# A change to a kernel

A Trainium2 kernel in raw Bass. Each change is traced through the code before it is run; then its result is given, and at the end why.

## The inputs

From the reference program:

~~~python
kernel_name = 'mk_macaron_d1_jaxref_r4_4d23a0'
_drawn_inputs = setup_inputs
def setup_inputs(seed: int=0):
    np.random.seed(seed)
    _w = jnp.asarray
    def _L0_attn_setup():
        import jax, jax.numpy as jnp
        import numpy as np
        EPS = 1e-08
        key = jax.random.key(seed)
        k0, k1, k2, k3 = jax.random.split(key, 4)
        B, S, D = (8, 512, 256)
        scale = 1.0 / np.sqrt(D)
        x = jax.random.normal(k0, (B, S, D), dtype=jnp.float32)
        Wq = jax.random.normal(k1, (D, D), dtype=jnp.float32) * scale
        Wk = jax.random.normal(k2, (D, D), dtype=jnp.float32) * scale
        Wv = jax.random.normal(k3, (D, D), dtype=jnp.float32) * scale
        return {'x': x, 'Wq': Wq, 'Wk': Wk, 'Wv': Wv}
    _L0_attn_in = _L0_attn_setup()
    def _L0_ffn_setup():
        import jax, jax.numpy as jnp
        import numpy as np
        D_MODEL = 256
        H_SHARED = 512
        H_ROUTED = 256
        N_EXPERTS = 8
        TOP_K = 2
        key = jax.random.key(seed)
        ks = jax.random.split(key, 8)
        B, T = (2, 512)
        sc_d = 1.0 / np.sqrt(D_MODEL)
        sc_hs = 1.0 / np.sqrt(H_SHARED)
        sc_hr = 1.0 / np.sqrt(H_ROUTED)
        return {'x': jax.random.normal(ks[0], (B, T, D_MODEL), dtype=jnp.float32), 'router_w': jax.random.normal(ks[1], (N_EXPERTS, D_MODEL), dtype=jnp.float32) * sc_d, 'router_bias': jnp.zeros((N_EXPERTS,), dtype=jnp.float32), 'sw1': jax.random.normal(ks[2], (D_MODEL, H_SHARED), dtype=jnp.float32) * sc_d, 'sw3': jax.random.normal(ks[3], (D_MODEL, H_SHARED), dtype=jnp.float32) * sc_d, 'sw2': jax.random.normal(ks[4], (H_SHARED, D_MODEL), dtype=jnp.float32) * sc_hs, 'ew1': jax.random.normal(ks[5], (N_EXPERTS, D_MODEL, H_ROUTED), dtype=jnp.float32) * sc_d, 'ew2': jax.random.normal(ks[6], (N_EXPERTS, H_ROUTED, D_MODEL), dtype=jnp.float32) * sc_hr}
    _L0_ffn_in = _L0_ffn_setup()
    _d = {'L0_attn_x': _L0_attn_in['x'], 'L0_attn_Wq': _L0_attn_in['Wq'], 'L0_attn_Wk': _L0_attn_in['Wk'], 'L0_attn_Wv': _L0_attn_in['Wv'], 'L0_ffn_router_w': _L0_ffn_in['router_w'], 'L0_ffn_router_bias': _L0_ffn_in['router_bias'], 'L0_ffn_sw1': _L0_ffn_in['sw1'], 'L0_ffn_sw3': _L0_ffn_in['sw3'], 'L0_ffn_sw2': _L0_ffn_in['sw2'], 'L0_ffn_ew1': _L0_ffn_in['ew1'], 'L0_ffn_ew2': _L0_ffn_in['ew2']}
    _x0 = _d['L0_attn_x']
    _d['L0_attn_x'] = jax.random.normal(jax.random.fold_in(jax.random.key(seed), 1), (8, 1024, 256), dtype=_x0.dtype)
    del _x0
    return _d
def setup_inputs(seed=0):
    import zlib
    import numpy as np
    out = dict(_drawn_inputs(seed))
    spreads = {'L0_ffn_router_bias': (0.0, 0.1)}
    factors = {}
    for name, (base, spread) in spreads.items():
        noise = np.random.default_rng([zlib.crc32(name.encode()), seed]).standard_normal(out[name].shape)
        drawn = base * np.exp(spread * noise) if base else spread * noise
        out[name] = jnp.asarray(drawn.astype(out[name].dtype))
    for name, factor in factors.items():
        out[name] = (out[name] * factor).astype(out[name].dtype)
    return out
~~~

## The kernel

This version passes the check below. Parts that the changes do not touch are left out, as marked.

~~~python
from contextlib import ExitStack
import numpy as np
import concourse.bass as bass
from concourse import mybir
F32 = mybir.dt.float32
F32R = mybir.dt.float32r
BF16 = mybir.dt.bfloat16
I32 = mybir.dt.int32
ALU = mybir.AluOpType
ACT = mybir.ActivationFunctionType
AX = mybir.AxisListType
P = 128
B, S, D = 8, 1024, 256
TOKENS = B * S
TILES = TOKENS // P
J = 4
CH = TILES // J
N = J * P
KD = D // P
FS = 512
M = FS // P
E, TOPK = 8, 2
HR = 256
BR = 2 * P
CAP = TOKENS + BR
ROW = D + 8
PAIRS = (TOPK * TOKENS + E * (BR - 1)) // BR
# ... lines 28 to 33 stand in the diff
NF = D // 2
HM = NF - 1
TINY = 1e-30
DVE_A, DVE_T, POOL_T, ACT_T = 86, 22, 20, 8
C_ID, C_TRI, C_ONE, C_RESE, C_RESJ = 0, 128, 256, 384, 416
C_BASE, C_STEP, C_COL, C_END = 448, 456, 464, 465
def constants():
# ... lines 41 to 62 left out
    tok = (TOPK * (p[:, None] + P * np.arange(TILES)[None, :])).astype(np.float32)
# ... lines 64 to 66 left out
    return {"c_main": c, "c_sign": sign, "c_fwd": fwd, "c_inv": inv, "c_tok": tok, "c_fill": fill}
class Tally:
    def __init__(self, eng, sem):
        self.eng, self.sem, self.n, self.reg = eng, sem, 0, 0
    def link(self, ins):
        self.n += 1
        ins.then_inc(self.sem, 1)
    def settle(self):
        self.eng.wait_ge(self.sem, self.reg + self.n)
# ... lines 76 to 90 left out
def inside(c, n):
    return not isinstance(c, int) or 0 <= c < n
def atleast(eng, sem, value):
    if not isinstance(value, int) or value > 0:
        eng.wait_ge(sem, value)
def build(nc, x, wq, wk, wv, rw, rb, sw1, sw3, sw2, ew1, ew2, c_main, c_fwd, c_inv, c_tok, c_fill, c_sign, out):
    ctx = ExitStack()
    with ctx:
        def sb(name, shape, dt):
            return ctx.enter_context(nc.sbuf_tensor(name, shape, dt))
        def sem(name):
            return ctx.enter_context(nc.semaphore(name))
        lists = nc.dram_tensor("lists", (E * CAP + SPARE, ROW), F32, kind="Internal").ap()
        results = nc.dram_tensor("results", (2 * TOKENS + 2 * SPARE, D), F32, kind="Internal").ap()
        X = sb("X", [P, TILES, D], F32)
        EW = {(w, h): sb(f"ew{w}_{h}", [P, E * KD * HR], F32R) for w in (1, 2) for h in "hl"}
        gates = sb("gates", [P, 2, TILES], F32)
        cst = sb("cst", [P, C_END], F32)
        tok = sb("tok", [P, TILES], F32)
        hist = sb("hist", [P, CH, E], F32)
        tri_b = sb("tri_b", [P, P], BF16)
        ones_b = sb("ones_b", [P, P], BF16)
        carry = sb("carry", [P, E], F32)
        table = sb("table", [1, 2 * PAIRS + E], I32)
        st = sb("st", [P, 2, J, 6], F32)
        mv = sb("mv", [P, 2, J, 2], F32)
        rstd = sb("rstd", [P, 2, J], F32)
        shift = sb("shift", [P, 2, J], F32)
        rstd_1 = sb("rstd_1", [P, TILES], F32)
        shift_a = sb("shift_a", [P, TILES], F32)
        plus_1 = sb("plus_1", [P, 2, J], F32)
        RW = {h: sb(f"rw{h}", [P, KD, E], F32R) for h in "hl"}
        neg_one = sb("neg_one", [P, J], F32)
        half_neg = sb("half_neg", [P, J], F32)
# ... lines 125 to 130 stand in the diff
        region_at = (nc.sbuf_base + 31) // 32 * 32
        region_size = (nc.sbuf_usable_end - region_at) // 32 * 32 - 32
        sb("region", [P, region_size], mybir.dt.uint8)
        cursor = {}
        def place(phase, name, shape, dt, at=None):
# ... lines 136 to 143 left out
        SW = {(w, h): place("a", f"sw{w}{h}", [P, 2 * FS], F32R) for w in (1, 3, 2) for h in "hl"}
        rows = place("a", "rows", [P, 2, J, ROW], F32)
        small = place("a", "small", [P, 14, J, E], F32)
        XT = {h: place("a", f"xt{h}", [P, 2, KD, N], F32R) for h in "hl"}
        gate_u = place("a", "gate_u", [P, 2, N], F32)
        sig_t = place("a", "sig_t", [E, N], F32)
        U = {h: place("a", f"u{h}", [P, M, N], F32R) for h in "hl"}
        tail_at = where["ul"] + 4 * M * N + 4 * 2 * J * (NF + 1) // 2
# ... lines 152 to 156 left out
        raw_sw = [{1: place("w", "raw_sw1", [P, 2 * FS], F32, where["rows"]),
                   3: place("w", "raw_sw3", [P, 2 * FS], F32, where["rows"] + 4 * 2 * FS),
                   2: place("w", "raw_sw2", [P, 2 * FS], F32, where["gate_u"])}]
        raw_sw.append({1: raw_sw[0][1], 3: raw_sw[0][3],
                       2: place("w", "raw_sw2_again", [P, 2 * FS], F32, where["rows"] + 2 * 4 * 2 * FS)})
# ... lines 162 to 172 left out
        at = [where["xth"] + (6 + i) * 4 * KD * HR for i in range(2)] + [where["sig_t"], where["ul"] + 4 * M * N]
# ... lines 174 to 180 left out
        SQ = place("t", "sq", [P, 2 * J, D], F32)
# ... lines 182 to 192 left out
        bank = ctx.enter_context(nc.psum_tensor("bank", [P, 8, 512], F32))
        def apart(eng):
            eng.sem_inc(s_passed, 1)
        s_passed = sem("passed")
        s_const, s_small, s_raw, s_raw_e = sem("const_in"), sem("small_ok"), sem("raw_in"), [sem("raw_e1"), sem("raw_e2")]
        s_whi, s_wlo, s_ehi, s_elo, s_rps = sem("w_hi"), sem("w_lo"), sem("e_hi"), sem("e_lo"), sem("router_w_ps")
        s_spare, s_mat, s_inv, s_mps, s_mhi, s_mlo = sem("spare_rows"), sem("mat_in"), sem("inv_in"), sem("mat_ps"), sem("mat_hi"), sem("mat_lo")
        s_x = [sem("x_in0"), sem("x_in1")]
        s_var, s_rstd = sem("var_ok"), sem("rstd_ok")
        s_xn, s_tps, s_xh, s_xl = sem("xn_ok"), sem("xt_ps"), sem("xt_h"), sem("xt_l")
        s_rt, s_rsig = sem("router_ps"), sem("router_sig")
        s_logit, s_prob, s_mask, s_rank, s_slot = (sem("logits"), sem("prob_ok"), sem("mask_ok"), sem("rank_ps"),
                                                   sem("slots_ok"))
# ... lines 206 to 211 stand in the diff
        s_bps, s_bh, s_bl, s_mm1, s_gelu = sem("xb_ps"), sem("xb_h"), sem("xb_l"), sem("h1_ps"), sem("gelu_ok")
        s_goal, s_w1h, s_w1l, s_hh, s_hl, s_yps, s_yok = sem("goal_ok"), sem("w1_h"), sem("w1_l"), sem("ht_h"), sem("ht_l"), sem("y_ps"), sem("y_ok")
        s_ysc = [sem(f"y_out{i}") for i in range(4)]
        s_yg, s_comb, s_txn, s_full, s_atp, s_ah, s_al = (sem("yg_in"), sem("combined"), sem("a_xn"), sem("shift_added"),
                                                         sem("a_xt_ps"), sem("a_xt_h"), sem("a_xt_l"))
        s_kps, s_vps, s_qps, s_cps, s_ptp = sem("k_ps"), sem("v_ps"), sem("q_ps"), sem("c_ps"), sem("p_t_ps")
        s_ksq, s_kev, s_ksum, s_root = sem("k_squares"), sem("k_out"), sem("k_sum"), sem("inverse")
        s_vused, s_kvd, s_px, s_cused = sem("v_used"), sem("kv_done"), sem("prefix_ok"), sem("c_used")
        s_qev, s_qsum = sem("q_out"), sem("q_sum")
        s_pc, s_p, s_ph, s_aps, s_aout = sem("p_sums"), sem("p_ok"), sem("p_h"), sem("a_ps"), sem("a_out")
        s_act = sem("act_chain")
        s_f = [sem(f"f_in{i}") for i in range(4)]
        s_fc, s_store = sem("f_combined"), sem("stored")
        s_dve, s_pool = sem("dve_chain"), sem("pool_chain")
# ... lines 226 to 231 left out
        def _(sp):
            sp.dma_start(cst[:], c_main).then_inc(s_const, 16)
            sp.dma_start(tok[:], c_tok).then_inc(s_const, 16)
            def shared_weights(layer):
                for w, src in ((1, sw1), (3, sw3), (2, sw2)):
                    k = KD if w != 2 else M
# ... lines 238 to 248 left out
            def load_x(c, par, half):
                atleast(sp, s_x[par], half * 16)
                sp.dma_start(X[:, bass.ds(c * J, J), :], x_d[:, bass.ds(c * J, J), :]).then_inc(s_x[par], 16)
            run_steps(sp, load_x, 0, 2, CH, CH, 2)
            def phase_b(layer):
                sp.wait_ge(s_ends, layer + 1)
                for e in range(E):
                    end = sp.value_load(table[0:1, 2 * PAIRS + e:2 * PAIRS + e + 1], min_val=e * CAP,
                                        max_val=e * CAP + TOKENS)
                    sp.dma_start(lists[bass.ds(end, BR), :], fill[e * BR:(e + 1) * BR, :]).then_inc(s_tail, 16)
# ... lines 259 to 261 left out
                for h in range(2):
                    sp.wait_ge(s_scat[h], J * 16 * CH * (layer + 1))
# ... lines 264 to 271 left out
                def last_part(n, slot, q):
# ... lines 273 to 278 left out
                    if inside(n - LOAD - 4, tiles):
                        sp.wait_ge(s_fc, n - (LOAD + 3) + EARLY * J * layer)
                        apart(sp)
                        if layer and slot == 3:
                            c = q - (LOAD // 4 + 1)
                            sp.dma_start(out_d[:, bass.ds(c * J, J), :], X[:, bass.ds(c * J, J), :]).then_inc(s_store, 16)
# ... lines 285 to 298 left out
            for c in range(EARLY, CH):
                atleast(sp, s_comb, c - EARLY)
# ... lines 301 to 307 left out
        def _(pool):
            ch = Tally(pool, s_pool)
            def rstd_of(q, count, chunk=None):
                pool.wait_ge(s_var, count)
                apart(pool)
                ch.link(pool.tensor_scalar(rstd[:, q, :], mv[:, q, :, 1], LN_EPS, 1.0, ALU.add, ALU.mult))
                ch.link(pool.tensor_tensor(shift[:, q, :], mv[:, q, :, 0], neg_one[:], ALU.mult))
# ... lines 315 to 317 left out
                if chunk is None:
                    pool.tensor_tensor(shift[:, q, :], shift[:, q, :], rstd[:, q, :], ALU.mult).then_inc(s_rstd, 1)
                else:
                    ch.link(pool.tensor_tensor(shift[:, q, :], shift[:, q, :], rstd[:, q, :], ALU.mult))
                    apart(pool)
                    ch.link(pool.tensor_scalar(plus_1[:, q, :], rstd[:, q, :], 1.0, 1.0, ALU.add, ALU.mult))
                    ch.settle()
                    apart(pool)
                    ch.link(pool.tensor_copy(rstd_1[:, bass.ds(chunk * J, J)], plus_1[:, q, :]))
                    pool.tensor_copy(shift_a[:, bass.ds(chunk * J, J)], shift[:, q, :]).then_inc(s_rstd, 1)
            def steps_a(layer):
                g0, v0 = CH * layer, 2 * CH * layer
                def step(s, par, half):
                    if inside(s + 3, CH):
                        rstd_of(1 - par, s + (v0 + 4))
# ... lines 333 to 342 stand in the diff
                                    apart(pool)
                                    ch.link(pool.tensor_scalar(number, number, 1.0, 1.0, ALU.add, ALU.mult))
                                ch.settle()
                                apart(pool)
                                for j in (2 * h, 2 * h + 1):
# ... lines 348 to 354 stand in the diff
                    pool.wait_ge(s_yok, n + (PAIRS * layer + 1))
                    apart(pool)
                    for blk in range(2):
                        pool.indirect_dma_start(
                            out=results,
                            out_offset=bass.IndirectOffsetOnAxis(ap=goal[:, u, blk:blk + 1], axis=0),
                            in_=YB[:, u % 4, blk, :], in_offset=None).then_inc(s_ysc[u % 4], 16)
                    if layer == 0 and isinstance(n, int) and n in (PAIRS - 5, PAIRS - 3):
# ... lines 363 to 368 left out
            def attention(s, par, half, meanwhile=None):
                prev, now, far = inside(s - 1, CH), inside(s, CH), inside(s + 2, CH)
                def power_sum(lo):
                    part = SQ[:, lo:lo + J]
                    return pool.tensor_tensor(part[:, :, 1:NF], part[:, :, 1:NF], part[:, :, NF + 1:], ALU.add)
                if now:
                    pool.wait_ge(s_ksq, s + 1)
                    power_sum(0).then_inc(s_ksum, 1)
                if prev:
                    pool.wait_ge(s_kvd, s)
                    atleast(pool, s_cps, s - 1)
                    if par == 1:
                        ch.link(pool.tensor_tensor(PX[:, 1, :], KV[:, 0, :], KV[:, 1, :], ALU.add))
                        ch.settle()
                        ch.link(pool.tensor_tensor(PX[:, 2, :], PX[:, 1, :], KV[:, 2, :], ALU.add))
                        ch.settle()
                        pool.tensor_tensor(PX[:, 3, :], PX[:, 2, :], KV[:, 3, :], ALU.add).then_inc(s_px, 1)
                    else:
                        ch.link(pool.tensor_tensor(PX[:, 0, :], PX[:, 3, :], KV[:, 0, :], ALU.add))
                        ch.settle()
                        ch.link(pool.tensor_tensor(PX[:, 1, :], PX[:, 0, :], KV[:, 1, :], ALU.add))
                        ch.settle()
                        pool.tensor_tensor(PX[:, 2, :], PX[:, 1, :], KV[:, 2, :], ALU.add).then_inc(s_px, 1)
# ... lines 392 to 398 left out
                if prev:
# ... lines 400 to 407 left out
                    pool.tensor_tensor(fq[:, :, hi], fq[:, :, hi], RB[:, J:, 1:NF], ALU.mult).then_inc(s_p, 1)
# ... lines 409 to 414 left out
        def _(act):
            def copy(o, i):
                return act.activation(o, i, ACT.Copy)
            def shared_weights(layer):
                act.wait_ge(s_raw, 128 + 48 * layer)
                for w in (1, 3, 2):
                    copy(SW[w, "h"][:], raw_sw[layer][w][:]).then_inc(s_whi, 1)
            def router_weights():
                act.wait_ge(s_rps, 1)
                copy(RW["h"][:], bank[:, 7, 0:KD * E].rearrange("p (k e) -> p k e", k=KD)).then_inc(s_whi, 1)
            def steps_a(layer):
                g0, v0 = CH * layer, 2 * CH * layer
                def sigmoid_gate(s, m):
                    n = s * M + (g0 * M + m)
                    act.wait_ge(s_hps, n + 1)
                    atleast(act, s_ul, n - 1)
                    act.activation(gate_u[:, m % 2, :], bank[:, 2 + 2 * (m % 2), :], ACT.Sigmoid).then_inc(s_sig, 1)
                def high_u(s, m):
                    n = s * M + (g0 * M + m)
                    act.wait_ge(s_u, n + 1)
                    if m == 0:
                        atleast(act, s_ops, s * 2 + 2 * g0)
                    copy(U["h"][:, m, :], gate_u[:, m % 2, :]).then_inc(s_uh, 1)
                def step(s, par, half):
                    now, nxt, far = inside(s, CH), inside(s + 1, CH), inside(s + 2, CH)
                    if now:
                        high_u(s, 0)
                        high_u(s, 1)
                        sigmoid_gate(s, 2)
                    if nxt:
                        act.wait_ge(s_rt, s + (g0 + 2))
                        atleast(act, s_logit, s + (g0 + 1))
                        act.activation(sig_t[:], bank[0:E, 6, :], ACT.Sigmoid).then_inc(s_rsig, 1)
# ... lines 448 to 453 stand in the diff
                        copy(prob[:].rearrange("p j e -> p (j e)"), bank[:, 7, 0:J * E]).then_inc(s_prob, 1)
                    if far:
                        act.wait_ge(s_rstd, s + (v0 + 3))
                        for h in range(2):
                            atleast(act, s_scat[h], s * 64 + 64 * (g0 + 1) if now else 64 * g0)
                        for j in range(J):
                            ins = act.activation(rows[:, par, j, 0:D],
                                                 X[:, bass.ds((s + 2) * J + j, 1), :].rearrange("p a d -> p (a d)"),
                                                 ACT.Identity, bias=shift[:, par, j:j + 1], scale=rstd[:, par, j:j + 1])
                        ins.then_inc(s_xn, 1)
                    if now:
                        high_u(s, 3)
                    if nxt:
                        sigmoid_gate(s + 1, 0)
                        sigmoid_gate(s + 1, 1)
# ... lines 469 to 474 stand in the diff
            def expert_weights():
                for w in (1, 2):
                    act.wait_ge(s_raw_e[w - 1], 16)
                    raw = raw_ew[w][:].rearrange("p e k n -> p (e k n)")
                    for i in range(0, E * KD * HR, 1024):
                        copy(EW[w, "h"][:, i:i + 1024], raw[:, i:i + 1024]).then_inc(s_ehi, 1)
            def phase_b(layer):
                p0 = PAIRS * layer
                def rows_high(s, u):
                    act.wait_ge(s_bps, s + (p0 + 3))
                    atleast(act, s_mm1, s + (p0 - 1))
                    copy(XBT["h"][:, (u + 2) % 4].rearrange("p k b t -> p (k b t)"),
                         bank[:, 1 - u % 2, :]).then_inc(s_bh, 1)
                def weight_high(s, u):
                    e = act.value_load(table[0:1, bass.ds(s + (PAIRS + 2), 1)], min_val=0, max_val=E - 1)
                    atleast(act, s_mm1, s + p0)
                    copy(W1["h"][:, (u + 2) % 3], EW[1, "h"][:].rearrange("p (e n) -> p e n", e=E)[:, bass.ds(e, 1), :]
                         .rearrange("p a n -> p (a n)")).then_inc(s_w1h, 1)
                def step(s, u, q):
                    par = u % 2
                    if isinstance(s, int) and s < 0:
                        weight_high(s, u)
                        rows_high(s, u)
                    elif inside(s + 2, PAIRS):
                        rows_high(s, u)
                        weight_high(s, u)
                    if inside(s, PAIRS):
                        act.wait_ge(s_mm1, s + (p0 + 1))
                        atleast(act, s_hl, s + (p0 - 1))
                        act.activation(HB[:, par], bank[:, 2 + par, :], ACT.Gelu).then_inc(s_gelu, 1)
                        act.wait_ge(s_gelu, s + (p0 + 1))
                        atleast(act, s_yps, s + (p0 - 3))
                        copy(HT["h"][:, u % 4].rearrange("p m t -> p (m t)"), HB[:, par]).then_inc(s_hh, 1)
                    if layer == 0 and isinstance(s, int) and s == PAIRS - 2:
# ... lines 509 to 512 left out
                    if layer and inside(s - SHIFT, TILES):
                        if isinstance(s, int) and s == SHIFT:
                            act.wait_ge(s_xout, 4 * CH)
                        xt = X[:, bass.ds(s - SHIFT, 1), :].rearrange("p a d -> p (a d)")
                        act.activation(xt, xt, ACT.Identity,
                                       bias=shift_a[:, bass.ds(s - SHIFT, 1)]).then_inc(s_full, 1)
                act.wait_ge(s_table, layer + 1)
                act.wait_ge(s_hps, M * CH * (layer + 1))
# ... lines 521 to 528 left out
            def attention(s, par, half):
                prev, now, nxt, far = inside(s - 1, CH), inside(s, CH), inside(s + 1, CH), inside(s + 2, CH)
                part = slice(0 if now else J, 2 * J if prev else J)
                power, inverse = SQ[:, part, 0:NF + 1], RB[:, part]
                kq_ps = bank[:, 2:4, :].rearrange("p b (j d) -> p (b j) d", j=2)
                if now:
# ... lines 535 to 537 left out
                    copy(FK[:], kq_ps).then_inc(s_kev, 1)
# ... lines 539 to 546 left out
                if inside(s - 2, CH):
                    act.wait_ge(s_ptp, s - 1)
                    atleast(act, s_aps, s * 2 - 4)
                    copy(VT[:], bank[:, 0:2, :]).then_inc(s_ph, 1)
# ... lines 551 to 559 left out
                if nxt:
# ... lines 561 to 563 left out
                    copy(XA["h"][:], bank[:, 0:2, :]).then_inc(s_ah, 1)
# ... lines 565 to 578 left out
            def attention_weights(n, i):
                for k in range(KD):
                    act.wait_ge(s_mps, 2 * n + k + 1)
                    copy(WF["h"][:, k, i, :], bank[:, WEIGHT_BANK[i] + k, 0:D]).then_inc(s_mhi, 1)
# ... lines 583 to 586 left out
            copy(XA["h"][:], bank[:, 0:2, :]).then_inc(s_ah, 1)
# ... lines 588 to 607 left out
        def _(pe):
            def three(o, a, b, first, last):
                pe.matmul(o, a("h"), b("h"), start=first, stop=False)
                pe.matmul(o, a("h"), b("l"), start=False, stop=False)
                return pe.matmul(o, a("l"), b("h"), start=False, stop=last)
# ... lines 613 to 620 left out
            def steps_a(layer):
                g0 = CH * layer
# ... lines 623 to 649 left out
                def ranks(c, par):
                    g = c + g0
# ... lines 652 to 658 left out
                def hidden(c, par, m):
                    n = c * M + (g0 * M + m)
                    atleast(pe, s_u, n - 1)
                    for w, o in ((1, 2 + 2 * (m % 2)), (3, 3 + 2 * (m % 2))):
                        for k in range(KD):
                            ins = three(bank[:, o, :], lambda h: SW[w, h][:, k * FS + m * P:k * FS + (m + 1) * P],
                                        lambda h: XT[h][:, par, k, :], k == 0, k == KD - 1)
                    ins.then_inc(s_hps, 1)
                def down(c, par, half):
                    g = c + g0
                    if half == 0:
                        pe.wait_ge(s_ul, g * M + M)
                        if inside(c + 1, CH):
                            pe.wait_ge(s_rsig, g + 2)
                        atleast(pe, s_xout, g * 2)
                    elif inside(c + 2, CH):
                        pe.wait_ge(s_xl, g + 3)
                    for i in range(2):
                        j = 2 * half + i
                        for m in range(M):
                            ins = three(bank[:, 6 if half == 0 else 0, i * D:(i + 1) * D],
# ... lines 680 to 685 stand in the diff
                        ins = pe.transpose(bank[0:1, 7, 256 + i * PAIRS:256 + (i + 1) * PAIRS], blocks[0:PAIRS, i:i + 1],
                                           ident[0:PAIRS, 0:PAIRS])
                    ins.then_inc(s_trow, 1)
                def step(s, par, half):
                    now, nxt, far = inside(s, CH), inside(s + 1, CH), inside(s + 2, CH)
                    if now:
                        hidden(s, par, 2)
                    if nxt:
                        router(s + 1, 1 - par)
                    if now:
                        hidden(s, par, 3)
                    if isinstance(s, int) and s == CH - 1:
                        table_rows()
                    if nxt:
                        probabilities(s + 1, 1 - par)
                        hidden(s + 1, 1 - par, 0)
                        hidden(s + 1, 1 - par, 1)
# ... lines 703 to 709 stand in the diff
                return step
            def attention_weights(i):
                for m in range(KD):
                    for k in range(KD):
                        ins = pe.matmul(bank[:, WEIGHT_BANK[i] + m, 0:D], raw_w[i][:, k, m * P:(m + 1) * P],
# ... lines 715 to 721 left out
            def phase_b(layer):
                p0 = PAIRS * layer
                def load_expert(s, par):
                    pe.reg_load(offset[par], table[0:1, bass.ds(s + PAIRS, 1)])
                def weights_at(par):
                    return pe.snap(offset[par], min_val=0, max_val=E - 1)
                def expert(w, h, e, lo, n):
                    v = EW[w, h][:].rearrange("p (e n) -> p e n", e=E)
                    return v[:, bass.ds(e, 1), lo:lo + n].rearrange("p a n -> p (a n)")
                def step(s, u, q):
                    par = u % 2
                    if inside(s + 2, PAIRS):
                        slot = (u + 2) % 4
# ... lines 735 to 741 stand in the diff
                                                   XB[:, slot, blk, k * P:(k + 1) * P], ident)
                        ins.then_inc(s_bps, 1)
# ... lines 744 to 749 stand in the diff
                        atleast(pe, s_gelu, s + (p0 - 1))
                        for m in range(KD):
                            for k in range(KD):
                                ins = three(bank[:, 2 + par, m * BR:(m + 1) * BR],
# ... lines 754 to 759 left out
                    if inside(s - 2, PAIRS):
                        pe.wait_ge(s_hl, s + (p0 - 1))
                        atleast(pe, s_yok, s + (p0 - 3))
                        for blk in range(2):
                            for m in range(KD):
                                ins = three(bank[:, 6 + par, blk * D:(blk + 1) * D],
# ... lines 766 to 768 left out
                    if layer == 0 and isinstance(s, int) and s == PAIRS - 1:
# ... lines 770 to 773 left out
                    if layer == 0 and isinstance(s, int) and s == PAIRS:
                        pe.wait_ge(s_txn, 1)
                        transposed(XN_FIRST[0])
                    if layer == 0 and isinstance(s, int) and s == PAIRS + 1:
# ... lines 778 to 782 left out
            def attention(s, par, half):
                prev, now, nxt, old = inside(s - 1, CH), inside(s, CH), inside(s + 1, CH), inside(s - 2, CH)
# ... lines 785 to 859 left out
        def _(dve):
# ... lines 861 to 873 left out
            def shared_weights(layer):
                if layer:
                    dve.wait_ge(s_kvd, CH)
                for i, w in enumerate((1, 3, 2)):
                    dve.wait_ge(s_whi, 4 * layer + i + 1)
                    low(SW[w, "l"][:], raw_sw[layer][w][:], SW[w, "h"][:]).then_inc(s_wlo, 1)
# ... lines 880 to 884 left out
            def steps_a(layer):
                g0 = CH * layer
# ... lines 887 to 893 left out
                def route(c):
# ... lines 895 to 920 left out
                    dve.tensor_tensor_scan(inc_b[:, 1].rearrange("p e j -> p (e j)"), res_j,
                                           slotv.rearrange(flat), 0.0, ALU.mult, ALU.add).then_inc(s_mask, 1)
                def gate(c):
                    ch.settle()
                    for k in range(TOPK):
                        ch.link(dve.tensor_tensor(prod2[:, k], pick2[:, k], prob[:], ALU.mult))
                    ch.settle()
                    ch.link(dve.tensor_reduce(gsum[:, 0:2 * J].rearrange("p (k j) -> p k j", k=2), prod2, AX.X, ALU.add))
                    ch.settle()
                    ch.link(dve.tensor_tensor(gsum[:, 8:12], gsum[:, 0:J], gsum[:, J:2 * J], ALU.add))
                    ch.settle()
                    ch.link(dve.tensor_scalar(gsum[:, 12:16], gsum[:, 8:12], GATE_EPS, 0.5, ALU.is_gt, ALU.mult))
                    ch.link(dve.tensor_scalar(gsum[:, 16:20], gsum[:, 8:12], GATE_EPS, None, ALU.add))
                    ch.settle()
                    ch.link(dve.reciprocal(gsum[:, 16:20], gsum[:, 16:20]))
                    ch.link(dve.tensor_scalar(gsum[:, 20:24], gsum[:, 12:16], -1.0 / TOPK, 0.5 / TOPK,
                                              ALU.mult, ALU.add))
                    ch.settle()
                    ch.link(dve.tensor_tensor(gsum[:, 16:20], gsum[:, 16:20], gsum[:, 12:16], ALU.mult))
                    ch.settle()
                    for k in range(TOPK):
                        ch.link(dve.tensor_tensor(gsum[:, 4 * k:4 * k + 4], gsum[:, 4 * k:4 * k + 4], gsum[:, 16:20],
                                                  ALU.mult))
                    ch.settle()
                    for k in range(TOPK):
                        ins = dve.tensor_tensor(gates[:, k, bass.ds(c * J, J)], gsum[:, 4 * k:4 * k + 4],
                                                gsum[:, 20:24], ALU.add)
                        if k == 0:
                            ch.link(ins)
                    ins.then_inc(s_gated, 1)
# ... lines 951 to 970 left out
                def hidden(s, m):
# ... lines 972 to 976 left out
                    dve.tensor_tensor(gu, gu, bank[:, 3 + 2 * (m % 2), :], ALU.mult).then_inc(s_u, 1)
                def low_u(s, m):
                    n = s * M + (g0 * M + m)
                    dve.wait_ge(s_uh, n + 1)
                    low(U["l"][:, m, :], gate_u[:, m % 2, :], U["h"][:, m, :]).then_inc(s_ul, 1)
# ... lines 982 to 984 left out
                def block_table():
# ... lines 986 to 996 left out
                    ch.link(dve.tensor_scalar(whole, used, float(BR - 1), None, ALU.add))
# ... lines 998 to 1003 left out
                    ch.link(dve.tensor_tensor(at[:, 0:G].rearrange(groups, e=E), begun[:, 0:G].rearrange(groups, e=E),
                                              bc(base.unsqueeze(1), [P, CH, E]), ALU.add))
                    ch.settle()
                    ch.link(dve.tensor_tensor_scan(cum[:, 1:1 + G], ones_f, used, 0.0, ALU.mult, ALU.add))
                    ch.settle()
                    ch.link(dve.tensor_tensor(at[:, 0:G], at[:, 0:G], cum[:, 0:G], ALU.subtract))
                    ch.link(dve.tensor_scalar(at[:, G:G + 1], cum[:, G:G + 1], -1.0, float(E * CAP), ALU.mult, ALU.add))
# ... lines 1011 to 1013 left out
                    ch.link(dve.tensor_tensor(prod[:, 0:G].rearrange(groups, e=E), past[:, 0:G].rearrange(groups, e=E),
                                              bc(cst[:, C_STEP:C_STEP + E].unsqueeze(1), [P, CH, E]), ALU.mult))
                    ch.settle()
                    ch.link(dve.tensor_tensor(jump[:, 0:G], jump[:, 0:G], past[:, 0:G], ALU.mult))
                    ch.link(dve.tensor_reduce(blocks[:, 1:2], prod[:, 0:G], AX.X, ALU.add))
                    ch.settle()
                    ch.link(dve.tensor_reduce(blocks[:, 0:1], jump[:, 0:G], AX.X, ALU.add))
                    ch.settle()
                    dve.tensor_tensor(blocks[:, 0:1], blocks[:, 0:1], col, ALU.add).then_inc(s_tcol, 1)
                def table_out():
                    dve.wait_ge(s_trow, layer + 1)
                    dve.tensor_copy(table[:, 0:2 * PAIRS], bank[0:1, 7, 256:256 + 2 * PAIRS]).then_inc(s_table, 1)
                def step(s, par, half):
                    now, nxt, far = inside(s, CH), inside(s + 1, CH), inside(s + 2, CH)
                    if isinstance(s, int) and s == CH - 1:
                        block_table()
# ... lines 1030 to 1035 stand in the diff
                    if inside(s + 3, CH):
                        if layer == 0:
                            dve.wait_ge(s_x[1 - par], half * 16 + 32 + 16 * par)
                            apart(dve)
                        stats(s + 3, 1 - par)
                    if now:
# ... lines 1042 to 1046 left out
                        if isinstance(s, int) and s == CH - 1:
                            table_out()
                    if nxt:
                        route(s + 1)
                    if now:
                        low_u(s, 3)
                    if nxt:
                        hidden(s + 1, 0)
                        places(s + 1, 1 - par)
                        if isinstance(s, int) and s + 2 == CH:
                            expert_ends()
                        hidden(s + 1, 1)
# ... lines 1059 to 1066 stand in the diff
                    ch.link(dve.memset(rows[:, par, :, D:ROW], 0.0))
                ch.link(dve.tensor_copy(carry[:], cst[:, C_BASE:C_BASE + E]))
                ch.settle()
                return step
            def phase_b(layer):
                p0 = PAIRS * layer
                dve.wait_ge(s_table, layer + 1)
                dve.wait_ge(s_hps, M * CH * (layer + 1))
# ... lines 1075 to 1079 left out
                def weight_low(s, u):
                    e = dve.value_load(table[0:1, bass.ds(s + (PAIRS + 2), 1)], min_val=0, max_val=E - 1)
                    atleast(dve, s_mm1, s + p0)
                    dve.tensor_copy(W1["l"][:, (u + 2) % 3], EW[1, "l"][:].rearrange("p (e n) -> p e n", e=E)
                                    [:, bass.ds(e, 1), :].rearrange("p a n -> p (a n)")).then_inc(s_w1l, 1)
                def step(s, u, q):
                    par, slot = u % 2, (u + 2) % 4
                    if isinstance(s, int) and s < 0:
                        weight_low(s, u)
                        rows_low(s, u)
                    elif inside(s + 2, PAIRS):
# ... lines 1091 to 1096 left out
                    if inside(s - 2, PAIRS):
                        dve.wait_ge(s_yps, s + (p0 - 1))
                        atleast(dve, s_ysc[slot], (q * 3 + ((u + 2) // 4 - 1)) * 32 + YW[slot] * layer)
# ... lines 1100 to 1102 left out
                def last_tile(s, u, q):
                    t, slot = s - ADD, (u + 12 - ADD % 12) % 4
                    xt = X[:, bass.ds(t, 1), :].rearrange("p a d -> p (a d)")
# ... lines 1106 to 1137 left out
            def attention(s, par, half, meanwhile=None):
                prev, now, nxt, far = inside(s - 1, CH), inside(s, CH), inside(s + 1, CH), inside(s + 2, CH)
                lo, hi = slice(1, NF), slice(NF + 1, D)
                if inside(s - 3, CH):
                    dve.wait_ge(s_txn, s - 2)
                    for h in range(2):
                        dve.wait_ge(s_aps, s * 2 + (h - 5))
                        apart(dve)
                        for i in range(2):
                            t = s * J + (2 * h + i - 3 * J)
                            xt = X[:, bass.ds(t, 1), :].rearrange("p a d -> p (a d)")
# ... lines 1149 to 1151 left out
                if prev:
# ... lines 1153 to 1156 left out
                    dve.tensor_tensor(KV[:, :, hi], FK[:, :, hi], RB[:, 0:J, 1:NF], ALU.mult).then_inc(s_kvd, 1)
                step_next = meanwhile() if meanwhile else None
                if far and isinstance(s, int) and s + 2 >= EARLY:
                    c = s + 2
                    dve.wait_ge(s_yg, (c - EARLY) * 16 + 16)
                    for k in range(TOPK):
                        for j in range(J):
                            t = c * J + j
                            xt = X[:, bass.ds(t, 1), :].rearrange("p a d -> p (a d)")
# ... lines 1166 to 1177 left out
                if now:
# ... lines 1179 to 1185 left out
                    dve.tensor_tensor(FK[:], FK[:], v_ps, ALU.mult).then_inc(s_vused, 1)
# ... lines 1187 to 1193 left out
                if prev:
# ... lines 1195 to 1201 left out
                    dve.tensor_tensor(fq, c_ps, fq, ALU.mult).then_inc(s_cused, 1)
# ... lines 1203 to 1246 left out
~~~

## The check

Each version is built for the chip and then run in the instruction-level simulator with its race detector on. The run must end, and the outputs must be finite and agree with the reference within bounds. A version can fail by a data race, a semaphore race, a deadlock, NaN or inf, wrong values, a read of memory that it has not written, or a refusal by the build. The simulator fills memory that was never written with NaN and refuses most reads of bytes that still belong to an earlier tile. The race detector takes semaphore waits and drains, with what follows from them, as order. Queue order serves between TensorE's matmuls and transposes, except in the row-tile case below; on another engine it does not order a compute instruction's write after an earlier compute instruction's read, whatever the distance. It also counts as data races, when nothing orders them, two engines on one PSUM bank and 32-partition quadrant, reads included; two matmuls from different row tiles of one tiling mode into one bank and quadrant; and two Pool instructions in which different Q7 cores both read or both write the same 16 partitions, the cores being counted from each operand's start partition. A wait on an engine's compute instruction covers its earlier compute instructions. Most reads of SBUF or PSUM bytes last written under another tensor's name are refused, padding included.

## Change 1, to the kernel above

~~~diff
--- before.py
+++ after.py
@@ -28,6 +28,7 @@
 SPARE = E * BR
 WAY, LOAD, ADD, SHIFT = 10, 20, 19, 8
 EARLY = 12
+LAST_BANK = [0, 6, 2, 3]
 WEIGHT_BANK = [2, 4, 6]
 TURNS = [(PAIRS - i + 3) // 4 for i in range(4)]
 LN_EPS, FFT_EPS, GATE_EPS = 1e-5, 1e-8, 1e-9
@@ -125,6 +126,7 @@
         bias_r = sb("bias_r", [P, J, E], F32)
         fft_eps = sb("fft_eps", [P, 1], F32)
         tiny = sb("tiny", [P, 1], F32)
+        warm = sb("warm", [P, 1], F32)
         ident = cst[:, C_ID:C_ID + P]
         tri_f = cst[:, C_TRI:C_TRI + P]
         ones_f = cst[:, C_ONE:C_ONE + P]
@@ -206,6 +208,7 @@
         s_hps, s_sig, s_u, s_uh, s_ul = sem("h_ps"), sem("sig_ok"), sem("u_ok"), sem("u_hi"), sem("u_lo")
         s_ops, s_xout, s_gated = sem("o_ps"), sem("x_out"), sem("gates_ok")
         s_scat = [sem("scattered0"), sem("scattered1")]
+        s_again = sem("rows_again")
         s_ends, s_tcol, s_trow, s_table, s_tail = (sem("ends_ok"), sem("table_col"), sem("table_ps"), sem("table_ok"),
                                                    sem("tail_rows"))
         s_xb = [sem(f"xb_in{i}") for i in range(4)]
@@ -333,10 +336,17 @@
                     if inside(s + 1, CH):
                         c, g, q = s + 1, s + (g0 + 1), 1 - par
                         pool.wait_ge(s_slot, g + 1)
+                        final = isinstance(c, int) and c == CH - 1
                         for k in range(TOPK):
+                            part = 1 - q if final and k else q
                             for h in range(2):
-                                atleast(pool, s_scat[h], g * 64 + 32 * k)
-                                number = rows[:, q, 2 * h:2 * h + 2, D:D + 1]
+                                number = rows[:, part, 2 * h:2 * h + 2, D:D + 1]
+                                if part != q:
+                                    pool.wait_ge(s_again, layer + 1)
+                                    ch.link(pool.tensor_copy(number, tok[:, bass.ds(c * J + 2 * h, 2)].unsqueeze(2)))
+                                    ch.settle()
+                                else:
+                                    atleast(pool, s_scat[h], g * 64 + 32 * k)
                                 if k == 0:
                                     ch.link(pool.tensor_copy(number, tok[:, bass.ds(c * J + 2 * h, 2)].unsqueeze(2)))
                                 else:
@@ -348,7 +358,7 @@
                                     pool.indirect_dma_start(
                                         out=lists,
                                         out_offset=bass.IndirectOffsetOnAxis(ap=slots[:, q, k, j:j + 1], axis=0),
-                                        in_=rows[:, q, j, :], in_offset=None).then_inc(s_scat[h], 16)
+                                        in_=rows[:, part, j, :], in_offset=None).then_inc(s_scat[h], 16)
                 return step
             def phase_b(layer):
                 def step(n, u, q):
@@ -448,6 +458,8 @@
                     if now:
                         high_u(s, 2)
                         sigmoid_gate(s, 3)
+                        if not nxt:
+                            act.activation(warm[:], tiny[:], ACT.Gelu)
                     if nxt:
                         act.wait_ge(s_logit, s + (g0 + 2))
                         atleast(act, s_gated, s + (g0 + 1))
@@ -469,6 +481,10 @@
                     if far:
                         act.wait_ge(s_tps, s + (g0 + 3))
                         copy(XT["h"][:, par, :, :], bank[:, 0:2, :]).then_inc(s_xh, 1)
+                    if nxt and not far:
+                        for h in range(2):
+                            act.wait_ge(s_scat[h], 64 * (g0 + CH - 1))
+                        copy(rows[:, par, :, 0:D], rows[:, 1 - par, :, 0:D]).then_inc(s_again, 1)
                 act.wait_ge(s_wlo, 4 + 3 * layer)
                 act.wait_ge(s_elo, 8)
                 return step
@@ -680,6 +696,21 @@
                                         lambda h: U[h][:, m, j * P:(j + 1) * P],
                                         lambda h: SW[2, h][:, m * D:(m + 1) * D], m == 0, m == M - 1)
                     ins.then_inc(s_ops, 1)
+                def last_down():
+                    g = CH - 1 + g0
+                    pe.wait_ge(s_xout, g * 2)
+                    pe.wait_ge(s_u, g * M + 3)
+                    for parts in ((0, 1, 2), (3,)):
+                        pe.wait_ge(s_ul, g * M + parts[-1] + 1)
+                        for half in range(2):
+                            for i in range(2):
+                                j = 2 * half + i
+                                for m in parts:
+                                    ins = three(bank[:, LAST_BANK[j], 0:D],
+                                                lambda h: U[h][:, m, j * P:(j + 1) * P],
+                                                lambda h: SW[2, h][:, m * D:(m + 1) * D], m == 0, m == M - 1)
+                            if parts[-1] == M - 1:
+                                ins.then_inc(s_ops, 1)
                 def table_rows():
                     pe.wait_ge(s_tcol, layer + 1)
                     for i in range(2):
@@ -703,7 +734,9 @@
                         ranks(s + 1, 1 - par)
                     if far:
                         transposes(s + 2, par)
-                    if now:
+                    if isinstance(s, int) and s == CH - 1:
+                        last_down()
+                    elif now:
                         down(s, par, 0)
                         down(s, par, 1)
                 pe.wait_ge(s_wlo, 4 + 3 * layer)
@@ -735,7 +768,7 @@
                         pe.wait_ge(s_xb[slot], (q * 3 + (u + 2) // 4) * 16 + (YW[slot] // 2 * layer + 16))
                         atleast(pe, s_bl, s + (p0 + 1))
                         if isinstance(s, int) and s == -1:
-                            pe.wait_ge(s_xout, 2 * CH * (layer + 1))
+                            pe.wait_ge(s_xout, 2 * CH * (layer + 1) - 1)
                         for k in range(KD):
                             for blk in range(2):
                                 ins = pe.transpose(bank[:, 1 - par, (2 * k + blk) * P:(2 * k + blk + 1) * P],
@@ -744,6 +777,8 @@
                     if inside(s - 2, PAIRS):
                         before = weights_at(par)
                     if inside(s, PAIRS):
+                        if isinstance(s, int) and s == 0:
+                            pe.wait_ge(s_xout, 2 * CH * (layer + 1))
                         pe.wait_ge(s_bl, s + (p0 + 1))
                         pe.wait_ge(s_w1h, s + (p0 + 1))
                         pe.wait_ge(s_w1l, s + (p0 + 1))
@@ -1030,6 +1065,12 @@
                     if inside(s - 1, CH):
                         for h in range(2):
                             dve.wait_ge(s_ops, s * 2 + (2 * g0 + h - 1))
+                            if isinstance(s, int) and s == CH:
+                                for j in (2 * h, 2 * h + 1):
+                                    xt = X[:, (CH - 1) * J + j, :]
+                                    ins = dve.scalar_tensor_tensor(xt, bank[:, LAST_BANK[j], 0:D], 0.5, xt, ALU.mult, ALU.add)
+                                ins.then_inc(s_xout, 1)
+                                continue
                             xc = X[:, bass.ds(s * J + (2 * h - J), 2), :]
                             dve.scalar_tensor_tensor(xc, bank[:, 6 if h == 0 else 0, :].rearrange("p (j d) -> p j d", j=2),
                                                      0.5, xc, ALU.mult, ALU.add).then_inc(s_xout, 1)
@@ -1059,8 +1100,10 @@
                     if far:
                         dve.wait_ge(s_xh, s + (g0 + 3))
                         low(XT["l"][:, par], bank[:, 0:2, :], XT["h"][:, par]).then_inc(s_xl, 1)
-                    if nxt:
+                    if nxt and far:
                         gate(s + 1)
+                    if now and not nxt:
+                        gate(s)
                 dve.wait_ge(s_wlo, 4 + 3 * layer)
                 dve.wait_ge(s_elo, 8)
                 for par in range(2):
~~~

### Trace

1. Hunks, in order.
 - `LAST_BANK = [0, 6, 2, 3]`: a PSUM bank per tile j of the last chunk.
 - `warm`, [P,1] F32 in SBUF.
 - `s_again`, one semaphore.
 - Pool steps_a: the last chunk's k=1 scatter reads `rows[:, part]` with part = 1-q.
 - ACT: Gelu into `warm` at the last step.
 - ACT: copy `rows[:, 1-par]` to `rows[:, par]` at `nxt and not far`, increments `s_again`.
 - PE: `last_down()` replaces `down` at s = CH-1.
 - PE phase_b: `s_xout` threshold lowered by 1 at s=-1, with the full wait at s=0.
 - DVE: last add per tile from `LAST_BANK`.
 - DVE: `gate(CH-1)` moves from step CH-2 to the end of step CH-1.

2. Constants: TILES = 64, CH = 16, g0 = 16*layer. Is s a Python int at 13..16? `inside(s+3, CH)` must turn False at 13, and `inside` returns True for a non-int, so the passing code needs ints there. The new tests `c == CH - 1` (s=14), `nxt and not far` (s=14), `now and not nxt` (s=15) and `s == CH` (s=16) fire once per layer. At s=-1, nxt and far are both True, so neither ACT branch fires early.

3. Rows parity. Chunk c sits in `rows[:, c%2]`, since ACT at s writes chunk s+2 to par. At s=14, par=0: chunk 15 is in rows[1] and the copy goes into rows[0]. Pool has q=1, part=0. These agree. Both tensors are F32, so Copy changes no bits of normal values.

4. Is rows[0] free when ACT copies? Its readers are chunk 14's scatters and transposes. Per half, one chunk gives 2 k x 2 j x 16 = 64. ACT waits `s_scat[h]` >= 64*(g0+15), which is chunks 0..14. Could chunk 15's increments meet that wait early? Pool at k=0 has `atleast(pool, s_scat[h], g * 64 + 32 * k)` = 64*(g0+15) before its first chunk 15 scatter of each half, so no increment past that value mixes in. The transposes of chunk 14 were met by ACT's `s_tps` wait at s=12.

5. Does ACT read its own rows[1] safely? It was written at s=13 with `s_xn`. In the same step ACT waits `s_tps` >= s+g0+3 for chunk 15, and that transpose consumes the normalised rows, though the body of `transposes` is left out. ACT at s=14 also waits `s_rt` for router(15), further down that chain. A same-engine read after write on ACT needs a wait or an explicit drain; here it is such a semaphore path, and this one goes through PE.

6. Pool k=1 at s=14. `pool.wait_ge(s_again, layer + 1)`, then tensor_copy of tok into column D of rows[0], `ch.settle()`, then the `+1` op, `ch.settle()`, then the DMAs. The number becomes tok+1, as before. Column D of rows[0] was read by chunk 14's DMAs, finished in step 4. Columns D+1..ROW were zeroed for both par by the memset. `slots[:, q, k]` keeps q. The k=0 DMAs in flight read rows[1], which nobody writes. All operands are SBUF, legal for Pool. The ACT copy touches 0:D only, clear of the Pool's column D.

7. Cycle over `s_again`? ACT at s=14 waits on scatters issued by Pool at s=13, never on chunk 15's k=1. Pool waits on ACT. No ring. The scatter total stays 1024 per half and layer, which SP waits for.

8. `warm`: source `tiny`. Its initialising line is left out, but it is a start-of-kernel constant, and ACT at s=15 is behind many DVE and Pool completions. The same-engine write in layer 1 is separated by waits on other engines that waited on ACT. Gelu(tiny) is finite. The space total cannot be formed; growth is one padded slot.

9. `last_down` accumulation. Pass one: banks 0, 6, 2, 3 with m = 0,1,2, start at m=0. Pass two: m=3, stop. Four groups are open at once, each in its own bank, so no `first_mm` clears another's bits. The output is 256 columns. `s_ops` goes up twice (half 0, half 1), so totals hold.

10. Are the banks free? Banks 0 and 6: down(14) was read by DVE, counted by `s_xout` >= 2g = 30. Router(15) in bank 6 came before down(14), which waited `s_rsig`. Transposes(15) in bank 0 came before down(13) half 1, which waited `s_xl`. Banks 2 and 3: hidden(15,2) is read by the sigmoid and by the DVE multiply. `pe.wait_ge(s_u, g * M + 3)` is exactly the m=2 product, written over ACT's sigmoid output, so both readers are behind it. Hidden(15,3) uses 4 and 5, untouched.

11. U readiness: `s_ul` >= g*M+3, then g*M+4. Low U follows high U by `s_uh`. Fine.

12. Deadlock at s=15: PE needs `s_tcol` (block_table, first in DVE's step), then `s_xout` 30 (DVE's next item, chunk 14), then `s_ul`. DVE needs `s_trow`, issued by PE before last_down. DVE at s=16 waits `s_ops` 31 and 32. No cycle.

13. DVE last add: h=0 reads banks 0, 6 with PE possibly still on 2, 3: different banks. h=1 reads 2, 3. `xt` and the bank slice are both [P,256], with one PSUM input. Only the second add of each half increments; a wait on it covers the first.

14. Phase B. s=-2 transposes into bank 1, which last_down never uses. s=-1 writes bank 0 after `s_xout` >= 31, which means banks 0 and 6 are read. s=0 writes bank 1 again, then waits 32 before bank 2; bank 3 comes at s=1, banks 6/7 at s>=2. Each reuse is behind its drain.

15. The late gate. Chunk 14's gate runs at s=13, where far holds, so ACT's `s_gated` >= g0+15 at s=14 is reachable. ACT overwrites `prob` next in layer 1, at s=-1, after `s_gated` >= 16. At s=15 no route or places runs, so pick2 and prob stay unless block_table's scratch lies over them; that placement is left out.

16. Does a phase B writer reach `small` while the gate runs? The gate now follows `s_table`, which opens phase B. XB is 4*2*264*4 = 8448 bytes if its rows are ROW wide, exactly the size of `rows`. W1 would fit over XT. The lines that place these are left out, so an overlap with `small` can be neither shown nor excluded. Later readers of `gates` lie far past many DVE settles.

17. Weighing: bank reuse, counts and the duplicate rows buffer all close. The riskiest new access is the copy into rows[0] with its second scatter, closed by ACT's wait on `64 * (g0 + CH - 1)` and Pool's wait on `s_again`. What remains is a possible data race on `small` from the late gate. The forecast is a pass.

Verdict before the run: it passes the check (chance of passing: 75 in 100).

### Result

The version passed the check. It also gave the right result on a Trainium2 chip.

## Why change 1 passed

A near version failed with a data race:

~~~text
PsumBankConflict: PSUM bank conflict (core 0): PE WRITE(bank) and the earlier DVE READ(bank) both use PSUM bank 7, partitions 0-31, and nothing orders them: the earlier instruction is DVE instruction #1002 and engine PE is only synchronized with DVE instructions through #999.
Prior Instruction I-15033 : DVE TensorCopy wait:S[table_ps]>=1 out=[dt.int32@table_set:[[150, 1], [1, 142]]] in=[dt.float32@bank_set+3840:[[4096, 1], [1, 142]]]  update:S[table_ok]++1
[cut]
~~~

From that version to this one:

~~~diff
--- before.py
+++ after.py
@@ -29,5 +29,5 @@
 WAY, LOAD, ADD, SHIFT = 10, 20, 19, 8
 EARLY = 12
-LAST_BANK = [6, 2, 3, 7]
+LAST_BANK = [0, 6, 2, 3]
 WEIGHT_BANK = [2, 4, 6]
 TURNS = [(PAIRS - i + 3) // 4 for i in range(4)]
@@ -768,4 +768,6 @@
                         pe.wait_ge(s_xb[slot], (q * 3 + (u + 2) // 4) * 16 + (YW[slot] // 2 * layer + 16))
                         atleast(pe, s_bl, s + (p0 + 1))
+                        if isinstance(s, int) and s == -1:
+                            pe.wait_ge(s_xout, 2 * CH * (layer + 1) - 1)
                         for k in range(KD):
                             for blk in range(2):
~~~

`last_down` opens four accumulation groups at once and so needs four free banks. The easiest break is a bank that another engine is still reading.

The near version had `LAST_BANK = [6, 2, 3, 7]`. Its j=3 group wrote bank 7 with nothing ordering that write after `table_out`, which copies the block table from there. Offset 3840 is 7*512+256, and the 142 elements are 2*71. The message names that DVE TensorCopy, #1002, with PE synchronised only through #999. `last_down` waits for `s_xout`, `s_u` and `s_ul`, and no printed PE wait names `s_table`. Its second `s_ul` wait, for m=3, would cover `table_out`, since `low_u(s, 3)` follows it on DVE, but the first pass writes the bank before that wait. It is likely that #999 is the `s_ul` increment for m=2, ahead of `table_out`.

`LAST_BANK = [0, 6, 2, 3]` leaves bank 7 alone. `pe.wait_ge(s_xout, g * 2)` frees banks 0 and 6, and `pe.wait_ge(s_u, g * M + 3)` frees 2 and 3. Bank 0 is also the target of the phase B transposes at s=-1. They now wait for `2 * CH * (layer + 1) - 1`, 31 in layer 0, by which time the half reading banks 0 and 6 is done. Leaving that wait out is not run.

The deciding rule, that two engines on one bank and quadrant need an order even at disjoint columns, comes from the Trainium skill's PSUM page and the message.

The trace in hindsight. The forecast was right. Steps 10, 13 and 14 decided it: each of the four banks is free before `last_down`, and each reuse follows its drain, with thresholds 30 and 31 in layer 0. The trace never set bank 7 and `table_out` beside the new bank list, which is where the near version failed.

Steps 5, 8, 15 and 16 lean on left-out lines: the body of `transposes`, the initialisation of `tiny`, and the placement of scratch and of phase B buffers over `small`. The result settles the doubt in 15 and 16 as far as the check goes: no race on `small` was reported and the values agree. The correct chip run agrees but does not prove an order.

To carry over. When matmul groups move to other PSUM banks, list every engine that still reads each bank, small side reads such as a table copy at other columns included, and find the PE wait that covers each. Then check the next phase's first write to every newly used bank.
